# A change to a kernel

A Trainium2 kernel in raw Bass. Each change is traced through the code before it is run; then its result is given, and at the end why.

## The inputs

From the reference program:

~~~python
kernel_name = 'mk_prb_d1_jaxref_r4_5f0852'
~~~

The reference program's inputs, by name, type and shape:

~~~text
L0_attn_x: float32 [4, 512, 1024]
L0_attn_Wq: float32 [1024, 1024]
L0_attn_bq: float32 [1024]
L0_attn_Wk: float32 [1024, 1024]
L0_attn_bk: float32 [1024]
L0_attn_Wv: float32 [1024, 1024]
L0_attn_bv: float32 [1024]
L0_attn_Wo: float32 [1024, 1024]
L0_attn_bo: float32 [1024]
L0_ffn_gate_q: int32 [3584, 1024]
L0_ffn_gate_s: float32 [3584, 8]
L0_ffn_up_q: int32 [3584, 1024]
L0_ffn_up_s: float32 [3584, 8]
L0_ffn_down_q: int32 [1024, 3584]
L0_ffn_down_s: float32 [1024, 28]
~~~

## The kernel

This version passes the check below. Parts that the changes do not touch are left out, as marked.

~~~python
from contextlib import ExitStack
import numpy as np
import concourse.bass as bass
from concourse import mybir
F32 = mybir.dt.float32
F16 = mybir.dt.float16
I32 = mybir.dt.int32
ALU = mybir.AluOpType
ACT = mybir.ActivationFunctionType
AX_X = mybir.AxisListType.X
P = 128
HI, LO = 0, 1
BANK = 512
def build(nc, x_in, Wq, bq, Wk, bk, Wv, bv, Wo, bo, gate_q, gate_s, up_q, up_s, down_q, down_s, out):
    B, S, H = x_in.shape
    T = B * S
    KT = H // P
    DH = 32
    NH = H // DH
    TG = P // DH
    GROUPS = P // TG
    INTER = gate_q.shape[0]
    NI = INTER // P
    TT = T // P
    HALF = T // 2
    CHUNK = T // 4
    CT = CHUNK // P
    EPS = 1e-5
    THRESH = 0.001
    INV_SQRT_D = float(np.float32(1.0 / np.sqrt(DH)))
    W_SCALE = 64.0
    ROWS = 8
    W_UNSCALE = 1.0 / W_SCALE
# ... lines 34 to 36 left out
    ctx_dram = nc.dram_tensor("ctx_scratch", [TT, P, TG, 2, KT, GROUPS], F16).ap()
    xt_dram = nc.dram_tensor("xt_scratch", [TT, P, 2, KT, P], F16).ap()
    with ExitStack() as whole:
        def sem(name):
            return whole.enter_context(nc.semaphore(name))
        def sb(stack, name, shape, dt):
            return stack.enter_context(nc.sbuf_tensor(name, shape, dt))
# ... lines 44 to 46 left out
        psum = whole.enter_context(nc.psum_tensor("banks", [P, 8, BANK], F32))
        with ExitStack() as st:
            wt = sb(st, "wt", [P, 3, 2, KT, H], F16)
            bias_qkv = sb(st, "bias_qkv", [P, 3, H], F32)
            x_tile = sb(st, "x_tile", [P, H], F32)
# ... lines 52 to 57 left out
            with ExitStack() as s1:
                w_rows = sb(s1, "w_rows", [P, ROWS, H], F32)
            with ExitStack() as s2:
                turned = sb(s2, "turned", [P, 3, P * NH], F16)
                probs_t = sb(s2, "probs_t", [P, GROUPS * P], F16)
                stacks = sb(s2, "stacks", [P, 3, NH, 4 * DH], F16)
                s_c = sb(s2, "s_c", [P, GROUPS, DH], F32)
                p_c = sb(s2, "p_c", [P, GROUPS, DH], F32)
                p_stack = sb(s2, "p_stack", [P, GROUPS, 4, DH], F16)
                ctx_parts = sb(s2, "ctx_parts", [P, TG, 2, KT, GROUPS], F16)
        LOWER = 74 * 1024
        lower = sb(whole, "lower", [P, LOWER // 4], F32)
# ... lines 70 to 74 left out
        def carve(*wanted):
            at, views = 0, []
            for shape, dt in wanted:
                n = int(np.prod(shape))
                words = n // 2 if dt == F16 else n
                view = lower[:, at:at + words]
                view = view if dt == F32 else view.bitcast(dt)
                names = "abcde"[:len(shape)]
                views.append(view.rearrange(f"p ({' '.join(names)}) -> p {' '.join(names)}",
                                            **dict(zip(names[1:], shape[1:]))))
                at += words
            assert at * 4 <= LOWER
            return views
        wo_rows, ctx_a, wo_t, ctx_b = carve(((2, H), F32), ((CT * TG, 2, KT, GROUPS), F16),
                                            ((2, KT, H), F16), ((CT * TG, 2, KT, GROUPS), F16))
        ctx_t = (ctx_a, ctx_b)
        q_raw, q_16, gu_t, down_t, g_acc, u_acc, h_sb, h_parts, down_tmp = carve(
# ... lines 92 to 96 left out
        const_ready = sem("const_ready")
        w_loaded = [sem(f"w_loaded{k}") for k in range(ROWS)]
        w_turned = sem("w_turned")
        w_hi = sem("w_hi")
        w_lo = sem("w_lo")
        bias_loaded = [sem(f"bias_loaded{k}") for k in range(4)]
        bias_turned = sem("bias_turned")
# ... lines 104 to 115 left out
        unit_copied = sem("unit_copied")
# ... lines 117 to 154 left out
        h_hi = sem("h_hi")
        h_lo = sem("h_lo")
        down_done = sem("down_done")
        down_copied = sem("down_copied")
        down_added = sem("down_added")
        tail_done = sem("tail_done")
        tail_added = sem("tail_added")
        res_loaded = [sem(f"res_loaded{k}") for k in range(4)]
        y_stored = sem("y_stored")
        anchors = sem("anchors")
        def anchor(eng):
            eng.sem_inc(anchors, 1)
        block = whole.enter_context(nc.Block())
        GATE, UP, DOWN = 0, 1, 2
        Q, K, V = 0, 1, 2
        STEPS = [["S0"], ["S1"], ["S2"], ["S3"], ["X"], ["T4"], ["T5"], [], ["T6"], [], ["T7"], [], [], ["R0"],
                 ["R1"], ["R2"], ["R3", "V0"], ["V1"], [], ["V2"], ["V3"], [], [], []]
        QUARTERS = len(STEPS)
        STATS_AT, ROOT_AT, NORM_AT, SHIFT_AT, EXP_AT, MASK_AT, DIVIDE_AT, P_AT = 0, 2, 2, 3, 5, 7, 7, 8
        LAST_UNITS = (QUARTERS - 2) // 2
        def walk(eng, first, body):
            first()
            body(1)
            with eng.Fori(2, TT - 1) as i:
                body(i)
            body(TT - 1)
            body(TT)
        BATCH_AT = {17: 0, 19: 1, 21: 2, 23: 3}
        BIAS_AT = {10: 0, 13: 1, 15: 2}
        STATS_1, ROOT_1, NORM_1, X_1 = 10, 11, 12, 13
        def opening(weights, first_x, quarter, second_x):
            first_x()
            for w in range(ROWS):
                weights(w)
            for w in range(ROWS, 3 * KT):
                weights(w)
                quarter(w - ROWS)
                second_x(w)
            for s in range(3 * KT - ROWS, 3 * KT):
                quarter(s)
        def steps_of(i, s):
            for name in STEPS[s]:
                kind, n = name[0], int(name[1:] or 0)
                if kind == "X":
                    if not isinstance(i, int) or i + 1 < TT:
                        yield kind, n
                elif kind == "R":
                    if projects(i):
                        yield kind, n
                else:
                    yield kind, n
        def wo_half(part, n2):
            n, k = n2 // 2, 4 * (n2 % 2)
            return wo_t[:, part, k:k + 4, n * P:(n + 1) * P]
        def wo_bank():
            return psum[:, 1, :].rearrange("p (k r) -> p k r", r=P)
        def output_bank(n):
            return n % 2 if n > KT else 0
        def projects(i):
            return not (isinstance(i, int) and i == TT)
        def wait_pos(eng, s, value):
            if not isinstance(value, int) or value > 0:
                eng.wait_ge(s, value)
        BATCH_BANK = 2
        def pair(n):
            return psum[:, 4 + 2 * n:6 + 2 * n, :].rearrange("p b c -> p (b c)")
        bias_rows = s_c[:].rearrange("p g d -> p (g d)")
        def rows_landed(w):
            return sum(16 if n < 2 * KT else 16 * TG for n in range(w % ROWS, w + 1, ROWS))
        def weight_pair(w):
            n = (4, 6, 2)[w % 3]
            return psum[:, n:n + 2, :].rearrange("p b c -> p (b c)")
        def batch_bank(m):
            return psum[:, BATCH_BANK + m % 2, :].bitcast(F16)
        def s_pair(k):
            return k % 2
        def v_pair(k):
            return (k + 1) % 2
        def block_of(k, r):
            src = pair(v_pair(k)).rearrange("p (g r a b) -> p r b a g", r=TG, a=KT, b=TG)
            return src[r * DH:(r + 1) * DH, r, :, :, :]
        def context_block(k, r, part):
            return ctx_parts[r * DH:(r + 1) * DH, :, part, :, 8 * k:8 * k + 8]
        def unit_view(u):
            return unit32[:, u % 2, :].rearrange("p (h d) -> p h d", d=DH)
        def stack_view(u, part):
            mat, x0 = u // 2, (u % 2) * (NH // 2)
            places = ((0, 1) if part == HI else (2, 3)) if mat == 0 else ((0, 2) if part == HI else (1, 3))
            return [stacks[:, mat, x0:x0 + NH // 2, n * DH:(n + 1) * DH] for n in places]
        k_turns = turned[:, K, :].rearrange("p (x t) -> p x t", t=P)
        def batch_matrix(m):
            return Q if m < 4 else V
        def batch_dest(eng, j, m):
            if batch_matrix(m) == Q:
                wait_pos(eng, s_done, j * 4)
            else:
                wait_pos(eng, pv_done, j * 4)
            return turned[:, batch_matrix(m), :].rearrange("p (t x) -> p t x", x=NH)\
                [:, :, 8 * (m % 4):8 * (m % 4) + 8]
        def batch_source(m):
            return batch_bank(m).rearrange("p (x t) -> p t x", t=P)
        FIRST_DOWN = 16
        EARLY = 16 - FIRST_DOWN // 2
        def downs(t, idx):
            if idx % 2:
                return
            if idx >= FIRST_DOWN and has_prev(t):
                yield 1, (idx - FIRST_DOWN) // 2
            if idx < FIRST_DOWN and not (isinstance(t, int) and t < 2):
                yield 2, EARLY + idx // 2
        def by_dve(d):
            return d % 8 in (0, 2)
        def slow_rank(d):
            return sum(not by_dve(e) for e in range(d))
        SLOTS = []
        for unit in range(32):
# ... lines 271 to 273 left out
        GU_SLOT = {unit: n for n, (kind, unit) in enumerate(SLOTS) if kind == "gu"}
        DOWN_SLOT = {unit: n for n, (kind, unit) in enumerate(SLOTS) if kind == "down"}
        def in_use(t, slot):
            kind, unit = SLOTS[slot]
            return kind == "gu" or not isinstance(t, int) or t >= 2 or (t == 1 and unit >= FIRST_DOWN)
        def is_first(slot):
            kind, unit = SLOTS[slot]
            return kind == "gu" and unit // 2 % 8 == 0
        def units_made(t, slot):
            before = (0, 32)[t] if isinstance(t, int) and t < 2 else 36 * t - 6
            return before + sum(in_use(t, n) for n in range(slot + 1))
        def adds_made(t, slot):
            before = (0, 28)[t] if isinstance(t, int) and t < 2 else 32 * t - 6
            return before + sum(in_use(t, n) and not is_first(n) for n in range(slot + 1))
        def has_prev(t):
            return not (isinstance(t, int) and t == 0)
        def has_next(t):
            return not (isinstance(t, int) and t == NI - 1)
        OUT = -1
        LEAD = 11
        TAIL = [(NI - 2, d) for d in range(EARLY, 16)] + [(NI - 1, d) for d in range(LEAD)]
# ... lines 295 to 297 left out
        def by_pool(item):
            return item[1] % 3 == 1 if item[0] == OUT else item[1] in (1, 3, 6, 9, 11, 14)
        TAIL_FROM = 12 * (NI - 2) + 6
        TAIL_POOL = [item for item in TAIL if by_pool(item)]
        TAIL_FAST = [item for item in TAIL if not by_pool(item)]
        def made_by(items, half):
            return 1 + max(n for n, (t, d) in enumerate(items) if t == NI - 1 and d // 8 == half)
        CONV_GATE, CONV_DOWN, CONV_UP = 9, 25, 29
        HI_AT0, HI_AT1 = 3, 13
        SILU_AT = {19: 0, 27: 1}
        POOL_AT = {0: ("h", 0), 4: ("l", 0), 7: ("h", 1), 18: ("l", 1)}
        def gu_pair(n):
            return psum[:, 2 * n:2 * n + 2, :].rearrange("p b c -> p (b c)")
        def turned_weights(mat, t):
            if mat == DOWN:
                return down_t[:, :, :, :].rearrange("p a k o -> p (a k o)")[:, bass.ds((t % 2) * KT * P, KT * P)]
            return gu_t[:, mat, :, :].rearrange("p k o -> p (k o)")
        h_flat = h_parts.rearrange("p a b c d -> p (a b c d)")
        def h_part(t, half, part):
            return h_flat[:, bass.ds((t % 2) * (4 * HALF) + (half * 2 + part) * HALF, HALF)]
        def tiles(eng, body):
            body(0)
            body(1)
            with eng.Fori(2, NI - 1) as t:
                body(t)
            body(NI - 1)
        @block.tensor
        def _(pe):
            mm, turn = nc.tensor.matmul, nc.tensor.transpose
            pe.wait_ge(const_ready, 2)
            def weights(w):
                pe.wait_ge(w_loaded[w % ROWS], rows_landed(w))
                wait_pos(pe, w_hi, w - 2)
                wait_pos(pe, w_lo, w - 2)
                for k in range(KT):
                    last = turn(weight_pair(w)[:, k * P:(k + 1) * P], w_rows[:, w % ROWS, k * P:(k + 1) * P],
                                ident32[:])
                last.then_inc(w_turned, 1)
            def project(i, s):
                u, ks = s // 4, range(2 * (s % 4), 2 * (s % 4) + 2)
                if s == 0:
                    pe.wait_ge(x_turned, i * 16 + 16)
                if s % 4 == 0:
                    wait_pos(pe, unit_copied, i * 6 + (u - 1))
                for k in ks:
                    for n, (wp, xp) in enumerate(((HI, HI), (LO, HI), (HI, LO))):
                        at = (i % 2) * (2 * KT * P) + (xp * KT + k) * P
                        last = mm(psum[:, u % 2, :], xt_tile[:, :, :].rearrange("p a b -> p (a b)")[:, bass.ds(at, P)],
                                  wt[:, u // 2, wp, k, (u % 2) * BANK:(u % 2 + 1) * BANK],
                                  start=(k == 0 and n == 0), stop=(k == KT - 1 and n == 2))
                if s % 4 == 3:
                    last.then_inc(unit_done, 1)
            def batch(j, m):
                mat = batch_matrix(m)
                if m % 4 == 0:
                    pe.wait_ge(unit_lo, j * 6 + (2 * mat + 2))
                wait_pos(pe, batch_out[m % 2], j * 4 + m // 2)
                for n in range(8):
                    last = turn(batch_bank(m)[:, n * P:(n + 1) * P], stacks[:, mat, 8 * (m % 4) + n, :], ident16[:])
                last.then_inc(batch_done, 1)
            def scores(j, k):
                if k == 0:
                    pe.wait_ge(batch_out[0], j * 4 + 2)
                    pe.wait_ge(batch_out[1], j * 4 + 2)
                    pe.wait_ge(k_turned, j * 16 + 16)
                    wait_pos(pe, ctx_lo, j * 4)
                elif k >= 2:
                    pe.wait_ge(s_out, j * 4 + (k - 1))
                for n in range(8):
                    at = (8 * k + n) * P
                    last = mm(pair(s_pair(k))[:, n * P:(n + 1) * P], turned[:, Q, at:at + P],
                              k_turns[:, :, TG * (8 * k + n):TG * (8 * k + n + 1)], start=True, stop=True)
                last.then_inc(s_done, 1)
            def head_products(j, k):
                if k == 0:
                    pe.wait_ge(batch_out[0], j * 4 + 4)
                    pe.wait_ge(batch_out[1], j * 4 + 4)
                    pe.wait_ge(s_out, j * 4 + 4)
                elif k >= 2:
                    pe.wait_ge(ctx_lo, j * 4 + (k - 1))
                pe.wait_ge(p_turned[k], j * 16 + 16)
                for n in range(8):
                    at = (8 * k + n) * P
                    last = mm(pair(v_pair(k))[:, n * P:(n + 1) * P], turned[:, V, at:at + P],
                              probs_t[:, at:at + P], start=True, stop=True)
                last.then_inc(pv_done, 1)
            def first_quarter(s):
                pe.wait_ge(w_hi, 4 * (s // 4) + 4)
                pe.wait_ge(w_lo, 4 * (s // 4) + 4)
                project(0, s)
                if s in BATCH_AT:
                    pe.wait_ge(w_hi, 3 * KT)
                    pe.wait_ge(w_lo, 3 * KT)
                    batch(0, BATCH_AT[s])
            def turn_wo(n2):
                n, half = n2 // 2, n2 % 2
                pe.wait_ge(wo_loaded[n % 2], 16 * (n // 2 + 1))
                if n2 == 0:
                    pe.wait_ge(unit_copied, TT * 6)
                else:
                    pe.wait_ge(wo_hi, n2)
                    pe.wait_ge(wo_lo, n2)
                for k in range(4):
                    last = turn(psum[:, 1, k * P:(k + 1) * P],
                                wo_rows[:, n % 2, (4 * half + k) * P:(4 * half + k + 1) * P], ident32[:])
                last.then_inc(wo_turned, 1)
            def output_unit(n, ks):
                c, ho = n // KT, n % KT
                if ks[0] == 0:
                    if n < KT:
                        pe.wait_ge(wo_hi, 2 * n + 2)
                        pe.wait_ge(wo_lo, 2 * n + 2)
                    if ho == 0:
                        pe.wait_ge(ctx_loaded[c % 2], 16 * (c // 2 + 1))
                    if n and n != KT + 1:
                        pe.wait_ge(proj_out, n if n <= KT else n - 1)
                for k in ks:
                    for m, (wp, cp) in enumerate(((HI, HI), (HI, LO), (LO, HI))):
                        last = mm(psum[:, output_bank(n), :], wo_t[:, wp, k, ho * P:(ho + 1) * P],
                                  ctx_t[c % 2][:, :, cp, k, :], start=(k == 0 and m == 0),
# ... lines 418 to 438 left out
            def first_tile():
                opening(weights, lambda: None, first_quarter, lambda w: None)
# ... lines 441 to 443 left out
            def pair_free(t, slot):
                tile_of, before = (t, slot - 3) if slot >= 3 else (t - 1, slot + 33)
                if slot < 3 and not has_prev(t):
                    return
                if not in_use(tile_of, before):
                    before -= 3
                if is_first(before):
                    unit = SLOTS[before][1]
                    pe.wait_ge(gu_first, tile_of * 4 + (2 * (unit // 16) + unit % 2 + 1))
                else:
                    pe.wait_ge(gu_added, adds_made(tile_of, before))
            def gate_up(t, idx):
                mat, g, half = idx // 16, idx // 2 % 8, idx % 2
                slot = GU_SLOT[idx]
                if idx in (0, 16):
                    pe.wait_ge(q_ready[mat], 16 * t + 16)
                pair_free(t, slot)
                for c in range(2):
                    for part in (HI, LO):
                        last = mm(psum[:, 2 * (slot % 3) + c, :], gu_t[:, mat, g, :],
                                  xt[:, (2 * half + c) * CT:(2 * half + c + 1) * CT, part, g, :],
                                  start=(part == HI), stop=(part == LO))
                last.then_inc(gu_done, 1)
            def down_fast(t, back, idx, d):
                slot = DOWN_SLOT[idx]
                down_operands(t - back, d)
                pair_free(t, slot)
                down_half(2 * (slot % 3), t - back, d, 0)
                down_half(2 * (slot % 3) + 1, t - back, d, 1).then_inc(gu_done, 1)
            def down_operands(t, d):
                if d == 0:
                    pe.wait_ge(q_ready[DOWN], 16 * t + 16)
                if d % 8 == 0:
                    pe.wait_ge(h_lo, t * 2 + (d // 8 + 1))
            def down_half(bank, t, d, c):
                half, ho = d // 8, d % 8
                weights = down_t[:, :, :, :].rearrange("p a k o -> p (a k o)")
                for part in (HI, LO):
                    at = (t % 2) * (4 * HALF) + ((half * 2 + part) * HALF + c * BANK)
                    last = mm(psum[:, bank, :], weights[:, bass.ds((t % 2) * (KT * P) + ho * P, P)],
                              h_flat[:, bass.ds(at, BANK)], start=(part == HI), stop=(part == LO))
                return last
            def down(t, d, n):
                down_operands(t, d)
                for c in range(2):
                    wait_pos(pe, down_copied, 2 * n + (c - 1))
                    down_half(6 + c, t, d, c).then_inc(down_done, 1)
# ... lines 491 to 493 left out
            def tile(t):
                for idx in range(32):
                    gate_up(t, idx)
                    for back, d in downs(t, idx):
                        if by_dve(d):
                            down_fast(t, back, idx, d)
                        else:
                            down(t - back, d, 12 * (t - back) + slow_rank(d))
# ... lines 502 to 504 left out
            def turn_out(u, pair_at, done, halves):
                for k in range(KT):
                    last = turn(psum[:, pair_at + k // 4, (k % 4) * P:(k % 4 + 1) * P],
                                acc[:, u // 8, k, (u % 8) * P:(u % 8 + 1) * P], ident32[:])
                    if k == KT - 1 or (halves and k == KT // 2 - 1):
                        last.then_inc(done, 1)
            for t, d in TAIL:
                pool_n = TAIL_FROM + slow
                if t == OUT and d % 8 == 0:
                    pe.wait_ge(down_added, 2 + TAIL_FROM + made_by(TAIL_POOL, d // 8))
                    pe.wait_ge(tail_added, made_by(TAIL_FAST, d // 8))
                if by_pool((t, d)):
                    if t == OUT:
                        pe.wait_ge(down_copied, 2 * pool_n)
                        turn_out(d, 6, down_done, True)
                    else:
                        down(t, d, pool_n)
                    slow += 1
                else:
                    if fast < 3:
                        pe.wait_ge(gu_added, adds_made(NI - 1, 33 + fast))
                    else:
                        pe.wait_ge(tail_added, fast - 2)
                    if t == OUT:
                        turn_out(d, 2 * (fast % 3), tail_done, False)
                    else:
                        down_operands(t, d)
                        down_half(2 * (fast % 3), t, d, 0)
                        down_half(2 * (fast % 3) + 1, t, d, 1).then_inc(tail_done, 1)
                    fast += 1
        @block.scalar
        def _(act):
            run = nc.scalar.activation
            def weights(w):
                act.wait_ge(w_turned, w + 1)
                run(wt[:, w // KT, HI, :, (w % KT) * P:(w % KT + 1) * P],
                    weight_pair(w).rearrange("p (k r) -> p k r", r=P), ACT.Copy,
                    scale=W_SCALE).then_inc(w_hi, 1)
            def root(i):
                act.wait_ge(ln_var, i + 1)
                run(ln_small[:, 3:4], ln_small[:, 2:3], ACT.Sqrt).then_inc(ln_std, 1)
            def x_part(i):
                act.wait_ge(xn_ready, i + 1)
                wait_pos(act, x_turned, i * 16)
                run(x_parts[:, HI, :], x_tile[:], ACT.Copy).then_inc(x_hi, 1)
            def unit_part(i, u):
                act.wait_ge(unit_copied, i * 6 + (u + 1))
                if u // 2 == K:
                    wait_pos(act, k_turned, i * 16)
                elif not isinstance(i, int) or i:
                    act.wait_ge(batch_done, i * 8 + (2 * (u // 2) - 4))
                dst, src = stack_view(u, HI), unit_view(u)
                for n in range(2):
                    last = run(dst[n], src, ACT.Copy)
                last.then_inc(unit_hi, 1)
            def batch_copy(j, m):
                act.wait_ge(batch_done, j * 8 + (m + 1))
                dst = batch_dest(act, j, m)
                run(dst, batch_source(m), ACT.Copy).then_inc(batch_out[0], 1)
            def scores_out(j, k):
                act.wait_ge(s_done, j * 4 + (k + 1))
                if k == 0:
                    wait_pos(act, mask_done, j)
                src = pair(s_pair(k)).rearrange("p (g h r) -> p g r h", r=TG, h=NH)
                for r in range(TG):
                    last = run(s_c[r * DH:(r + 1) * DH, 8 * k:8 * k + 8, :],
                               src[r * DH:(r + 1) * DH, :, r, :], ACT.Copy, scale=INV_SQRT_D)
                last.then_inc(s_out, 1)
            def exponentials(j):
                act.wait_ge(shifted, j + 1)
                run(p_c[:], p_c[:], ACT.Exp).then_inc(exp_done, 1)
            def prob_hi(j, q):
                if q == 0:
                    act.wait_ge(norm_done, j + 1)
                wait_pos(act, p_turned[q], j * 16)
                for n in range(2):
                    last = run(p_stack[:, 8 * q:8 * q + 8, n, :], p_c[:, 8 * q:8 * q + 8, :], ACT.Copy)
                last.then_inc(p_hi, 1)
            def head_products_hi(j, k):
                act.wait_ge(pv_done, j * 4 + (k + 1))
                if k == 0:
                    wait_pos(act, ctx_stored, j * 64)
                for r in range(TG):
                    last = run(context_block(k, r, HI), block_of(k, r), ACT.Copy)
                last.then_inc(ctx_hi, 1)
            def wo_part(n2):
                act.wait_ge(wo_turned, n2 + 1)
                if n2 == 0:
                    act.wait_ge(bias_loaded[3], 16)
                    act.wait_ge(unit_done, 6 * TT)
                run(wo_half(HI, n2), wo_bank(), ACT.Copy, scale=W_SCALE).then_inc(wo_hi, 1)
            def output_out(n):
                c, ho = n // KT, n % KT
                act.wait_ge(proj_done, n + 1)
                run(acc[:, c // 2, ho, (c % 2) * CHUNK:(c % 2 + 1) * CHUNK]
                    .rearrange("p (t g r) -> p t g r", g=GROUPS, r=TG),
                    psum[:, output_bank(n), :].rearrange("p (t r g) -> p t g r", r=TG, g=GROUPS), ACT.Identity,
                    bias=bias_o[:, ho:ho + 1], scale=W_UNSCALE).then_inc(proj_out, 1)
            def tile_2(i):
                for s in range(QUARTERS):
# ... lines 605 to 630 left out
            def first_quarter(s):
                if s % 4 == 0 and s:
                    unit_part(0, s // 4 - 1)
                if BATCH_AT.get(s, 1) % 2 == 0:
                    batch_copy(0, BATCH_AT[s])
                if s == QUARTERS - 1:
                    unit_part(0, 5)
            def second_x(w):
                if w == ROOT_1:
                    root(1)
                if w == X_1:
                    x_part(1)
            def first_tile():
                opening(weights, lambda: x_part(0), first_quarter, second_x)
            walk(act, first_tile, tile_2)
            def conv(mat, t):
                act.wait_ge(q_loaded[mat], t * 16 + 16)
                wait_pos(act, q_ready[mat], 16 * t)
                run(q_16[:, mat, :], q_raw[:, mat, :], ACT.Copy).then_inc(q_conv[mat], 1)
            act.wait_ge(xt_stored, 16 * TT)
            act.wait_ge(ctx_lo, TT * 4)
# ... lines 652 to 657 left out
            def first_group(t, mat, half):
                acc_of, scale = (g_acc, gate_scale) if mat == GATE else (u_acc, up_scale)
                act.wait_ge(gu_done, units_made(t, GU_SLOT[16 * mat + half]))
                if mat == UP:
                    wait_pos(act, h_done, t * 2 + (half - 1))
                else:
                    wait_pos(act, silu_done, t * 2 + (half - 1))
                anchor(act)
                run(acc_of[:, half, :], gu_pair(GU_SLOT[16 * mat + half] % 3), ACT.Copy,
                    scale=scale[:, :, :].rearrange("p t k -> p (t k)")[:, bass.ds(t * KT, 1)]).then_inc(gu_first, 1)
            def silu(t, half):
                act.wait_ge(gu_added, adds_made(t, GU_SLOT[14 + half]))
                wait_pos(act, h_lo, t * 2 + (half - 1))
                wait_pos(act, h_hi, t * 2 + (half - 1))
                run(h_sb[:, half, :], g_acc[:, half, :], ACT.Silu).then_inc(silu_done, 1)
            def hidden_hi(t, half):
                act.wait_ge(h_done, t * 2 + (half + 1))
                run(h_part(t, half, HI), h_sb[:, half, :], ACT.Copy).then_inc(h_hi, 1)
            def down_copy(t, d, n):
                scale = 1.0
                if not (isinstance(t, int) and t == OUT):
                    scale = down_scale[:, :, :].rearrange("p h t -> p (h t)")[:, bass.ds(t + (d % 8) * NI, 1)]
                act.wait_ge(down_added, n + 1)
                buffer = (n if isinstance(n, int) else slow_rank(d)) % 2
                for c in range(2):
                    act.wait_ge(down_done, 2 * n + (c + 1))
                    anchor(act)
                    run(down_tmp[:, buffer, c * BANK:(c + 1) * BANK], psum[:, 6 + c, :], ACT.Copy, scale=scale)\
                        .then_inc(down_copied, 1)
            def tile(t):
# ... lines 688 to 703 left out
            tiles(act, tile)
            for n, (t, d) in enumerate(TAIL_POOL):
                if n in (1, 3):
                    hidden_hi(NI - 1, n // 2)
                down_copy(t, d, TAIL_FROM + n)
        @block.vector
        def _(dve):
            v = nc.vector
            def layer_stats(i):
                dve.wait_ge(x_loaded, i * 16 + 16)
                for c in range(2):
                    v.bn_stats(stats[:, c, :], x_tile[:, c * 512:(c + 1) * 512]).then_inc(ln_stats, 1)
                dve.wait_ge(ln_stats, i * 2 + 2)
                anchor(dve)
                v.bn_aggr(ln_small[:, 0:2], stats[:, :, :]).then_inc(ln_mv, 1)
                dve.wait_ge(ln_mv, i + 1)
                v.tensor_scalar(ln_small[:, 2:3], ln_small[:, 1:2], EPS, None, ALU.add).then_inc(ln_var, 1)
            def layer_norm(i):
                dve.wait_ge(ln_std, i + 1)
                v.reciprocal(ln_small[:, 4:5], ln_small[:, 3:4]).then_inc(ln_rstd, 1)
                dve.wait_ge(ln_rstd, i + 1)
                v.tensor_scalar(x_tile[:], x_tile[:], ln_small[:, 0:1], ln_small[:, 4:5],
                                ALU.subtract, ALU.mult).then_inc(xn_ready, 1)
            def x_part(i):
                dve.wait_ge(x_hi, i + 1)
                v.tensor_tensor(x_parts[:, LO, :], x_tile[:], x_parts[:, HI, :], ALU.subtract).then_inc(x_lo, 1)
            def weights(w):
                at = slice((w % KT) * P, (w % KT + 1) * P)
                dve.wait_ge(w_hi, w + 1)
                v.scalar_tensor_tensor(out=wt[:, w // KT, LO, :, at],
                                       in0=weight_pair(w).rearrange("p (k r) -> p k r", r=P), scalar=W_SCALE,
                                       in1=wt[:, w // KT, HI, :, at], op0=ALU.mult,
                                       op1=ALU.subtract).then_inc(w_lo, 1)
            def unit_copy(i, u):
                dve.wait_ge(unit_done, i * 6 + (u + 1))
                wait_pos(dve, unit_lo, i * 6 + (u - 1))
                v.scalar_tensor_tensor(out=unit32[:, u % 2, :], in0=psum[:, u % 2, :], scalar=W_UNSCALE,
                                       in1=bias_qkv[:, u // 2, (u % 2) * BANK:(u % 2 + 1) * BANK],
                                       op0=ALU.mult, op1=ALU.add).then_inc(unit_copied, 1)
            def batch_copy(j, m):
                dve.wait_ge(batch_done, j * 8 + (m + 1))
                dst = batch_dest(dve, j, m)
                v.tensor_copy(dst, batch_source(m)).then_inc(batch_out[1], 1)
            def over_heads(ap):
                return ap.rearrange("p (g a) -> p g a", a=1).broadcast_to((P, GROUPS, DH))
            def softmax_shift(j):
                dve.wait_ge(s_out, j * 4 + 4)
                v.tensor_reduce(sums[:, 0, :], s_c[:], AX_X, ALU.max).then_inc(row_max, 1)
                dve.wait_ge(row_max, j + 1)
                wait_pos(dve, p_lo, j * 4)
                v.tensor_tensor(p_c[:], s_c[:], over_heads(sums[:, 0, :]), ALU.subtract).then_inc(shifted, 1)
            def softmax_mask(j):
                dve.wait_ge(exp_done, j + 1)
                v.scalar_tensor_tensor(out=p_c[:], in0=s_c[:], scalar=THRESH, in1=p_c[:],
                                       op0=ALU.is_gt, op1=ALU.mult).then_inc(mask_done, 1)
                dve.wait_ge(mask_done, j + 1)
                v.tensor_reduce(sums[:, 1, :], p_c[:], AX_X, ALU.add).then_inc(sum_done, 1)
            def softmax_divide(j):
                dve.wait_ge(sum_done, j + 1)
                v.reciprocal(sums[:, 2, :], sums[:, 1, :]).then_inc(recip_done, 1)
                dve.wait_ge(recip_done, j + 1)
                v.tensor_tensor(p_c[:], p_c[:], over_heads(sums[:, 2, :]), ALU.mult).then_inc(norm_done, 1)
            def head_products_lo(j, k):
                dve.wait_ge(ctx_hi, j * 4 + (k + 1))
                for r in range(TG):
                    last = v.tensor_tensor(context_block(k, r, LO), block_of(k, r), context_block(k, r, HI),
                                           ALU.subtract)
                last.then_inc(ctx_lo, 1)
            def wo_part(n2):
                dve.wait_ge(wo_hi, n2 + 1)
                v.scalar_tensor_tensor(out=wo_half(LO, n2), in0=wo_bank(), scalar=W_SCALE, in1=wo_half(HI, n2),
                                       op0=ALU.mult, op1=ALU.subtract).then_inc(wo_lo, 1)
            def tile_2(i):
                more = not isinstance(i, int) or i + 1 < TT
# ... lines 778 to 803 left out
            def first_quarter(s):
                if s in (4, 12):
                    dve.wait_ge(bias_loaded[s // 8], 16)
                if s == 20:
                    dve.wait_ge(bias_turned, 1)
                if s % 4 == 0 and s:
                    unit_copy(0, s // 4 - 1)
                if s == QUARTERS - 1:
                    unit_copy(0, 5)
                if BATCH_AT.get(s, 0) % 2:
                    batch_copy(0, BATCH_AT[s])
            def second_x(w):
                if w == STATS_1:
                    layer_stats(1)
                if w == NORM_1:
                    layer_norm(1)
                if w == X_1:
                    x_part(1)
            def first_tile():
                opening(weights, lambda: x_part(0), first_quarter, second_x)
            walk(dve, first_tile, tile_2)
            dve.wait_ge(scales_loaded, 3 * 16)
            def add_group(t, idx):
                mat, g, half = idx // 16, idx // 2 % 8, idx % 2
                acc_of, scale = (g_acc, gate_scale) if mat == GATE else (u_acc, up_scale)
                slot = GU_SLOT[idx]
                dve.wait_ge(gu_done, units_made(t, slot))
# ... lines 831 to 834 left out
                v.scalar_tensor_tensor(
                    out=acc_of[:, half, :], in0=gu_pair(slot % 3),
                    scalar=scale[:, :, :].rearrange("p t k -> p (t k)")[:, bass.ds(t * KT + g, 1)],
                    in1=acc_of[:, half, :], op0=ALU.mult, op1=ALU.add).then_inc(gu_added, 1)
            def hidden(t, half):
                dve.wait_ge(silu_done, t * 2 + (half + 1))
                dve.wait_ge(gu_added, adds_made(t, GU_SLOT[30 + half]))
                v.tensor_tensor(h_sb[:, half, :], h_sb[:, half, :], u_acc[:, half, :], ALU.mult).then_inc(h_done, 1)
            def hidden_lo(t, half):
                dve.wait_ge(h_hi, t * 2 + (half + 1))
                v.tensor_tensor(h_part(t, half, LO), h_sb[:, half, :], h_part(t, half, HI), ALU.subtract)\
                    .then_inc(h_lo, 1)
            def add_fast(t, back, idx, d):
                slot, half, ho = DOWN_SLOT[idx], d // 8, d % 8
                dve.wait_ge(gu_done, units_made(t, slot))
                if not isinstance(t, int) or t - back > 0:
                    dve.wait_ge(gu_added, adds_made(t - 1, slot))
                v.scalar_tensor_tensor(
                    out=acc[:, half, ho, :], in0=gu_pair(slot % 3),
                    scalar=down_scale[:, :, :].rearrange("p h t -> p (h t)")[:, bass.ds(t + (ho * NI - back), 1)],
                    in1=acc[:, half, ho, :], op0=ALU.mult, op1=ALU.add).then_inc(gu_added, 1)
            def tile(t):
                for idx in range(32):
                    if idx // 2 % 8:
                        add_group(t, idx)
                    for back, d in downs(t, idx):
                        if by_dve(d):
                            add_fast(t, back, idx, d)
# ... lines 863 to 866 left out
            for n, (t, d) in enumerate(TAIL_FAST):
# ... lines 868 to 873 left out
                else:
# ... lines 875 to 877 left out
                    v.scalar_tensor_tensor(
                        out=acc[:, half, ho, :], in0=gu_pair(n % 3), scalar=down_scale[:, ho, t:t + 1],
                        in1=acc[:, half, ho, :], op0=ALU.mult, op1=ALU.add).then_inc(tail_added, 1)
        @block.gpsimd
        def _(pool):
# ... lines 883 to 889 left out
            def lo_part(dst, src, hi):
                return g.tensor_tensor(dst, src, hi, ALU.subtract)
            def unit_part(i, u):
                pool.wait_ge(unit_hi, i * 6 + (u + 1))
                src, hi = unit_view(u), stack_view(u, HI)
                for n in range(2):
                    last = lo_part(stack_view(u, LO)[n], src, hi[n])
                last.then_inc(unit_lo, 1)
            def prob_lo(j, q):
                pool.wait_ge(p_hi, j * 4 + (q + 1))
                at = slice(8 * q, 8 * q + 8)
                for n in range(2):
                    last = lo_part(p_stack[:, at, 2 + n, :], p_c[:, at, :], p_stack[:, at, n, :])
                last.then_inc(p_lo, 1)
            def tile_2(i):
                for s in range(QUARTERS):
                    if s == P_AT:
                        for q in range(4):
                            prob_lo(i - 1, q)
                    if s % 4 == 3 and projects(i):
                        unit_part(i, s // 4)
            def first_units():
                for u in range(6):
                    unit_part(0, u)
                    if u == 1:
                        pool.wait_ge(bias_loaded[V], 16)
                        g.tensor_copy(bias_qkv[:, V, :].rearrange("p (d h) -> p d h", h=NH),
                                      bias_rows.rearrange("p (h d) -> p d h", d=DH)).then_inc(bias_turned, 1)
            walk(pool, first_units, tile_2)
            pool.sem_inc(down_added, 2)
            def add_down(at, half, ho):
                pool.wait_ge(down_copied, at * 2 + 2)
                pool.wait_ge(down_added, at + 1)
                buffer = (at if isinstance(at, int) else slow_rank(8 * half + ho)) % 2
                g.tensor_tensor(acc[:, half, ho, :], acc[:, half, ho, :], down_tmp[:, buffer, :],
                                ALU.add).then_inc(down_added, 1)
            def hidden(t, half):
                pool.wait_ge(silu_done, t * 2 + (half + 1))
                pool.wait_ge(gu_added, adds_made(t, GU_SLOT[30 + half]))
                g.tensor_tensor(h_sb[:, half, :], h_sb[:, half, :], u_acc[:, half, :], ALU.mult).then_inc(h_done, 1)
            def hidden_lo(t, half):
                pool.wait_ge(h_hi, t * 2 + (half + 1))
                g.tensor_tensor(h_part(t, half, LO), h_sb[:, half, :], h_part(t, half, HI), ALU.subtract)\
                    .then_inc(h_lo, 1)
            def tile(t):
                for idx in range(32):
                    for back, d in downs(t, idx):
                        if not by_dve(d):
                            add_down(12 * (t - back) + slow_rank(d), d // 8, d % 8)
                    if idx in POOL_AT and has_prev(t):
                        kind, half = POOL_AT[idx]
                        if kind == "h":
                            hidden(t - 1, half)
                        else:
                            hidden_lo(t - 1, half)
            tiles(pool, tile)
            for n, (t, d) in enumerate(TAIL_POOL):
                at = TAIL_FROM + n
                if t == OUT:
                    pool.wait_ge(down_copied, at * 2 + 2)
                    pool.wait_ge(res_loaded[d // 4], 16)
                    g.tensor_tensor(x_res[:, d, :], x_res[:, d, :], down_tmp[:, at % 2, :], ALU.add)\
                        .then_inc(down_added, 1)
                else:
                    add_down(at, d // 8, d % 8)
        @block.sync
        def _(sp):
            sp.dma_start(x_tile[:], x_rows[0:P, :]).then_inc(x_loaded, 16)
            def load_w(w):
                if w >= ROWS:
                    sp.wait_ge(w_turned, w - ROWS + 1)
                if w < 2 * KT:
                    sp.dma_start(w_rows[:, w % ROWS, :], (Wq, Wk)[w // KT][(w % KT) * P:(w % KT + 1) * P, :])\
                        .then_inc(w_loaded[w % ROWS], 16)
                else:
                    by_dim = Wv.rearrange("(h d) k -> d h k", d=DH)
                    for n in range(TG):
                        sp.dma_start(w_rows[n * NH:(n + 1) * NH, w % ROWS, :], by_dim[(w % KT) * TG + n, :, :])\
                            .then_inc(w_loaded[w % ROWS], 16)
            def load_x(i):
                sp.wait_ge(x_lo, i)
                sp.dma_start(x_tile[:], x_rows[bass.ds(i * P, P), :]).then_inc(x_loaded, 16)
            def xt_slot(i):
                return xt_tile[:, :, :].rearrange("p a b -> p (a b)")[:, bass.ds((i % 2) * (2 * KT * P), 2 * KT * P)]
            def turn_x(i):
                sp.wait_ge(x_lo, i + 1)
                anchor(sp)
                if not isinstance(i, int) or i > 1:
                    sp.wait_ge(xt_stored, i * 16 - 16)
                    anchor(sp)
                    sp.wait_ge(unit_done, i * 6 - 6)
                    anchor(sp)
                sp.dma_start_transpose(xt_slot(i).rearrange("p (n t) -> p n t", t=P),
                                       x_parts[:, :, :].rearrange("p a b -> p (a b)")).then_inc(x_turned, 16)
            def store_xt(i):
                sp.wait_ge(x_turned, i * 16 + 16)
                anchor(sp)
                src = xt_slot(i)
                sp.dma_start(xt_dram.rearrange("t p a k c -> t p (a k c)")[bass.ds(i, 1), :, :]
                             .rearrange("t p c -> (t p) c"), src).then_inc(xt_stored, 16)
            for w in range(ROWS):
                load_w(w)
            turn_x(0)
            load_x(1)
            for w in range(ROWS, 3 * KT):
                load_w(w)
                if w in BIAS_AT:
                    n = BIAS_AT[w]
                    sp.dma_start((bias_qkv[:, Q, :], bias_qkv[:, K, :], bias_rows)[n],
                                 (bq, bk, bv)[n].rearrange("(a n) -> a n", a=1).broadcast_to((P, H)))\
                        .then_inc(bias_loaded[n], 16)
                if w == X_1 + ROWS:
                    turn_x(1)
            sp.dma_start(bias_o[:], bo.rearrange("(g p) -> p g", p=P),
                         allow_slow_non_contiguous=True).then_inc(bias_loaded[3], 16)
            def store_context(j):
                sp.wait_ge(ctx_lo, j * 4 + 4)
                anchor(sp)
                tile = ctx_dram.rearrange("t p r a k g -> t p (r a k g)")[bass.ds(j, 1), :, :]\
                    .rearrange("t (b d) (r c) -> (t d) b r c", d=DH, r=TG)
                for r in range(TG):
                    sp.dma_start(tile[:, :, r, :], ctx_parts[r * DH:(r + 1) * DH, :, :, :, :]
                                 .rearrange("p b a k g -> p b (a k g)")).then_inc(ctx_stored, 16)
            def turn_k(i):
                if isinstance(i, int) and i == 0:
                    sp.wait_ge(w_turned, 3 * KT)
                sp.wait_ge(unit_lo, i * 6 + (2 * K + 2))
                anchor(sp)
                wait_pos(sp, s_done, i * 4)
                anchor(sp)
                sp.dma_start_transpose(k_turns, stacks[:, K, :, :].rearrange("p x c -> p (x c)"))\
                    .then_inc(k_turned, 16)
            def turn_probs(j, q):
                sp.wait_ge(p_lo, j * 4 + (q + 1))
                if q == 0:
                    anchor(sp)
                    wait_pos(sp, pv_done, j * 4)
                anchor(sp)
                at = slice(8 * q, 8 * q + 8)
                sp.dma_start_transpose(probs_t[:, :].rearrange("p (g c) -> p g c", c=P)[:, at, :],
                                       p_stack[:, at, :, :].rearrange("p g n h -> p (g n h)"))\
                    .then_inc(p_turned[q], 16)
            def load_context(c):
                sp.dma_start(ctx_t[c % 2].rearrange("p (t r) a k g -> p t (r a k g)", r=TG),
                             ctx_dram[c * CT:(c + 1) * CT].rearrange("t p r a k g -> p t (r a k g)"))\
                    .then_inc(ctx_loaded[c % 2], 16)
            def load_wo(n):
                if n >= 2:
                    sp.wait_ge(wo_turned, 2 * (n - 1))
                sp.dma_start(wo_rows[:, n % 2, :], Wo[n * P:(n + 1) * P, :]).then_inc(wo_loaded[n % 2], 16)
# ... lines 1040 to 1064 left out
            def first_tile():
                store_xt(0)
                turn_k(0)
                store_xt(1)
# ... lines 1069 to 1084 left out
            def load_q(mat, t):
                wait_pos(sp, q_conv[mat], t)
                anchor(sp)
                if mat == DOWN:
                    sp.dma_start(q_raw[:, DOWN, :].rearrange("p (h i) -> p h i", i=P),
                                 down_q[:, bass.ds(t * P, P)].rearrange("(h p) i -> p h i", p=P))\
                        .then_inc(q_loaded[mat], 16)
                else:
                    src = gate_q if mat == GATE else up_q
                    sp.dma_start(q_raw[:, mat, :], src[bass.ds(t * P, P), :]).then_inc(q_loaded[mat], 16)
# ... lines 1095 to 1112 left out
            def tile(t):
                load_q(GATE, t + 1)
                load_q(UP, t + 1)
                turn_q(GATE, t + 1)
                turn_q(DOWN, t)
                load_q(DOWN, t + 1)
                turn_q(UP, t + 1)
# ... lines 1120 to 1136 left out
_INS = ["L0_attn_x", "L0_attn_Wq", "L0_attn_bq", "L0_attn_Wk", "L0_attn_bk", "L0_attn_Wv", "L0_attn_bv",
        "L0_attn_Wo", "L0_attn_bo", "L0_ffn_gate_q", "L0_ffn_gate_s", "L0_ffn_up_q", "L0_ffn_up_s",
        "L0_ffn_down_q", "L0_ffn_down_s"]
_OUTS = [((4, 512, 1024), "float32")]
def kernel(**inputs):
# ... lines 1142 to 1147 left out
    for name in _INS:
        a = _np.ascontiguousarray(inputs[name])
        arrays[f"in_{name}_dram"] = a
        args.append(nc.dram_tensor(f"in_{name}_dram", a.shape, _mybir.dt.from_np(a.dtype), kind="ExternalInput").ap())
    for i, (shape, dtype) in enumerate(_OUTS):
        dt = _mybir.dt.from_np(_np.dtype(dtype))
        args.append(nc.dram_tensor(f"out_{i}_dram", shape, dt, kind="ExternalOutput").ap())
# ... lines 1155 to 1159 left out
~~~

## The check

Each version is built for the chip and then run in the instruction-level simulator with its race detector on. The run must end, and the outputs must be finite and agree with the reference within bounds. A version can fail by a data race, a semaphore race, a deadlock, NaN or inf, wrong values, a read of memory that it has not written, or a refusal by the build. The simulator fills memory that was never written with NaN and refuses most reads of bytes that still belong to an earlier tile.

## Change 1, to the kernel above

~~~diff
--- before.py
+++ after.py
@@ -220,10 +220,18 @@
             return psum[:, 4 + 2 * n:6 + 2 * n, :].rearrange("p b c -> p (b c)")
         bias_rows = s_c[:].rearrange("p g d -> p (g d)")
         def rows_landed(w):
-            return sum(16 if n < 2 * KT else 16 * TG for n in range(w % ROWS, w + 1, ROWS))
+            return 16 * (w // ROWS + 1)
         def weight_pair(w):
             n = (4, 6, 2)[w % 3]
             return psum[:, n:n + 2, :].rearrange("p b c -> p (b c)")
+        def weight_source(w):
+            return weight_pair(w).rearrange("p (k h d) -> p k h d", h=TG, d=DH)
+        def weight_place(w, part):
+            place = wt[:, w // KT, part, :, :]
+            at = slice((w % KT) * TG, (w % KT + 1) * TG)
+            if w // KT == V:
+                return place.rearrange("p k (d h) -> p k h d", h=NH)[:, :, at, :]
+            return place.rearrange("p k (h d) -> p k h d", d=DH)[:, :, at, :]
         def batch_bank(m):
             return psum[:, BATCH_BANK + m % 2, :].bitcast(F16)
         def s_pair(k):
@@ -537,9 +545,7 @@
             run = nc.scalar.activation
             def weights(w):
                 act.wait_ge(w_turned, w + 1)
-                run(wt[:, w // KT, HI, :, (w % KT) * P:(w % KT + 1) * P],
-                    weight_pair(w).rearrange("p (k r) -> p k r", r=P), ACT.Copy,
-                    scale=W_SCALE).then_inc(w_hi, 1)
+                run(weight_place(w, HI), weight_source(w), ACT.Copy, scale=W_SCALE).then_inc(w_hi, 1)
             def root(i):
                 act.wait_ge(ln_var, i + 1)
                 run(ln_small[:, 3:4], ln_small[:, 2:3], ACT.Sqrt).then_inc(ln_std, 1)
@@ -728,12 +734,13 @@
                 dve.wait_ge(x_hi, i + 1)
                 v.tensor_tensor(x_parts[:, LO, :], x_tile[:], x_parts[:, HI, :], ALU.subtract).then_inc(x_lo, 1)
             def weights(w):
-                at = slice((w % KT) * P, (w % KT + 1) * P)
                 dve.wait_ge(w_hi, w + 1)
-                v.scalar_tensor_tensor(out=wt[:, w // KT, LO, :, at],
-                                       in0=weight_pair(w).rearrange("p (k r) -> p k r", r=P), scalar=W_SCALE,
-                                       in1=wt[:, w // KT, HI, :, at], op0=ALU.mult,
-                                       op1=ALU.subtract).then_inc(w_lo, 1)
+                for at in ([slice(0, TG)] if w // KT != V else [slice(n, n + 1) for n in range(TG)]):
+                    last = v.scalar_tensor_tensor(out=weight_place(w, LO)[:, :, at, :],
+                                                  in0=weight_source(w)[:, :, at, :], scalar=W_SCALE,
+                                                  in1=weight_place(w, HI)[:, :, at, :], op0=ALU.mult,
+                                                  op1=ALU.subtract)
+                last.then_inc(w_lo, 1)
             def unit_copy(i, u):
                 dve.wait_ge(unit_done, i * 6 + (u + 1))
                 wait_pos(dve, unit_lo, i * 6 + (u - 1))
@@ -958,14 +965,8 @@
             def load_w(w):
                 if w >= ROWS:
                     sp.wait_ge(w_turned, w - ROWS + 1)
-                if w < 2 * KT:
-                    sp.dma_start(w_rows[:, w % ROWS, :], (Wq, Wk)[w // KT][(w % KT) * P:(w % KT + 1) * P, :])\
-                        .then_inc(w_loaded[w % ROWS], 16)
-                else:
-                    by_dim = Wv.rearrange("(h d) k -> d h k", d=DH)
-                    for n in range(TG):
-                        sp.dma_start(w_rows[n * NH:(n + 1) * NH, w % ROWS, :], by_dim[(w % KT) * TG + n, :, :])\
-                            .then_inc(w_loaded[w % ROWS], 16)
+                sp.dma_start(w_rows[:, w % ROWS, :], (Wq, Wk, Wv)[w // KT][(w % KT) * P:(w % KT + 1) * P, :])\
+                    .then_inc(w_loaded[w % ROWS], 16)
             def load_x(i):
                 sp.wait_ge(x_lo, i)
                 sp.dma_start(x_tile[:], x_rows[bass.ds(i * P, P), :]).then_inc(x_loaded, 16)
~~~

### Trace

1. The diff, hunk by hunk.
 - `rows_landed(w)` becomes `16 * (w // ROWS + 1)`: the threshold on `w_loaded[w % ROWS]`.
 - `weight_source` and `weight_place` are new: 4-D views of the PSUM bank pair (banks 4-5, 6-7 or 2-3) and of `wt`.
 - ACT `weights(w)`: same copy, now into `weight_place(w, HI)`; it increments `w_hi`.
 - DVE `weights(w)`: one instruction for Q and K, four for V, each with one `h`; the last increments `w_lo`.
 - SP `load_w`: Wv rows arrive in natural order by one DMA, where four strided DMAs stood.
 - Untouched: PE `first_quarter`, `project`, `opening`.

2. Load counts. KT = 8, ROWS = 8, so w runs 0..23 and each slot is used three times. Slot 0 takes w = 0, 8, 16, each adding 16, so the thresholds are 16, 32, 48, equal to `16 * (w // 8 + 1)`. Slot 7 takes 7, 15, 23 with the same numbers. Reuse of a slot is held by `sp.wait_ge(w_turned, w - ROWS + 1)`, which stays. With the next load of a slot issued only after the PE used the earlier one, no two DMAs in flight share a semaphore. Closed.

3. Are V's values placed in the right columns? The former load put `by_dim[(w % KT) * TG + n]` at rows n*32+h, so column 128*(w%8) + 32n + h held dimension d = 4*(w%8)+n of head h: column = d*32 + h. The new rows of block w are 128*(w%8) + 32*hl + d, that is head 4*(w%8)+hl. `weight_source` splits the 128 columns as h = 4, d = 32, and `weight_place` opens `wt` as `(d h)` with h = 4*(w%8)+hl, again column d*32 + h. The final layout matches, and `bias_turned` still produces (d h). Values close once all blocks are in.

4. Are the operands legal? The ACT destination for V is partition, k = 8 (step 1024), h = 4 (step 1), d = 32 (step 32): three free dims, partition from dim 0. The source has the shape [P, 8, 4, 32]. The DVE V pieces are [P, 8, 1, 32], with one PSUM input and one SBUF input, and an SBUF output in F16. For Q and K the h and d dims are adjacent and contiguous. PSUM is only read here, and one PSUM input respects the VectorE limit. No operand printed breaks a rule.

5. Are four DVE instructions covered by one increment? They write disjoint columns, and none reads another's output; HI was finished before `dve.wait_ge(w_hi, w + 1)` passed. The Trainium skill's PSUM page calls VectorE's queue strict FIFO, and the increment sits on the last instruction. The PE reuses the bank pair after `w_lo`. This closes.

6. The set of columns that one block fills has changed, so the readers of `wt` need checking. Formerly V block 16 filled columns 0..127, block 19 filled 384..511, and block 23 filled 896..1023. Now block 16 fills columns d*32 + 0..3 for all d, and block 23 fills d*32 + 28..31 for all d. Each block spans both halves of the row.
 Reader: `project(0, s)` with u = s // 4 reads `wt[:, u // 2, wp, k, (u % 2) * BANK:(u % 2 + 1) * BANK]`. For s = 16, u = 4: V, columns 0..511, k = 0, 1, both HI and LO. Those 512 columns now come from all eight blocks 16..23.
 Guard: `pe.wait_ge(w_hi, 4 * (s // 4) + 4)` and the same on `w_lo`. At s = 16 both thresholds are 20, which covers blocks 0..19. Under the old layout these were exactly the needed blocks; now 20..23 are missing.

7. For Q and K the columns per block are unchanged: s = 0 waits for 4 and reads blocks 0..3; s = 8 waits for 12 and reads K blocks 8..11; s = 15 waits for 16. These close. Only V is affected.

8. Does anything else on the PE order blocks 20..23 before s = 16? The PE order in `opening` is weights 0..7, then weights(w), quarter(w-8) for w = 8..23, then quarters 16..23.
 - weights(23) waits `w_hi` and `w_lo` at 21: blocks up to 20 are written. Blocks 21, 22, 23 remain.
 - quarter(15) waits 16 only.
 - `project(0, 16)` also has `wait_pos(pe, unit_copied, i * 6 + (u - 1))` = 3: units 0..2. On the DVE, `unit_copy(0, 2)` is issued at s = 12, inside the trip w = 20, after DVE weights(20). That again implies block 20 and no more.
 - `x_turned` is waited at s = 0 only.
 - The wait for `3 * KT` = 24 stands in `first_quarter` under `if s in BATCH_AT`, whose first s is 17, and it follows `project(0, s)`. So projections 16 and 17 are both issued before it.
 Therefore blocks 21..23 of V are written by ACT and DVE with no order against the PE reads at s = 16 and 17.

9. Would timing hide it? PE weights(23) can begin as soon as DVE finished block 20. Then the DVE still has blocks 21, 22 and 23 with four instructions each, while the PE has eight transposes, six matmuls of quarter 15, and then quarter 16. Block 23's LO is the last in a chain after its own transposes and HI copy, so the read likely comes early. In that case the first pass also meets bytes of `wt` not yet written. Either way the pair of accesses is unordered on every schedule.

10. Other places: u = 5 (s = 20..23) reads columns 512..1023 and waits 24, so it is whole. Later tiles run after the 24-wait at s = 17 on the same queue. Lines of `tile_2` are partly left out, but they come later.

11. Weighing. Placement, counts and operands close. The fault is `project(0, 16)` and `project(0, 17)` reading V columns from blocks 21..23 behind a wait of 20, where at best 21 is implied. No schedule supplies the missing edge, so a race report on `wt` between the PE's reads and the ACT and DVE writes is forecast; a read of unwritten bytes is the nearby alternative if the simulator stops at the read.

Verdict before the run: it fails with a data race (chance of passing: 4 in 100).

### Result

The version failed with a data race.

~~~text
RaceCondition: Single-core race (core 0)
READ(wt) without proper synchronization with prior op WRITE(wt) which is Activation instruction #32, but this READ is only synchronized with Activation instructions through #29.
Prior Instruction I-4215 : ACT Activation wait:S[w_turned]>=22 out=[dt.float16@wt_set+32788:[[49152, 128], [1024, 8], [1, 4], [32, 32]]] in=[dt.float32@banks_set+2048:[[4096, 128], [1, 1024]], 0, 64, 0] func=ActivationFunctionType.Copy  update:S[w_hi]++1
Current Instruction I-445 :  PE Matmult wait:S[unit_copied]>=3 out=[dt.float32@banks_set:[[4096, 128], [1, 512]]] in=[dt.float16@wt_set+32768:[[49152, 128], [1, 512]], dt.float16@xt_tile_set:[[4096, 128], [1, 128]]] start_tensor_calc=True stop_tensor_calc=False tile_size=(128, 128) tile_position=(0, 0) 
  F
~~~

## Trying a fix

Steps 6 and 8 found this: I-445, with `unit_copied` >= 3, is quarter 16's read of `wt`, and I-4215, at +32788, writes V block 21. A repair must make both first-tile V units wait for all 24 blocks; `first_quarter` holds those thresholds.

~~~diff
--- before.py
+++ after.py
@@ -391,6 +391,7 @@
                 last.then_inc(pv_done, 1)
             def first_quarter(s):
-                pe.wait_ge(w_hi, 4 * (s // 4) + 4)
-                pe.wait_ge(w_lo, 4 * (s // 4) + 4)
+                blocks = 3 * KT if s // 4 >= 2 * V else 4 * (s // 4) + 4
+                pe.wait_ge(w_hi, blocks)
+                pe.wait_ge(w_lo, blocks)
                 project(0, s)
                 if s in BATCH_AT:
~~~

From s = 16 both waits ask for 24, so every V column is written before it is read; Q and K keep their thresholds. The new wait closes no cycle: the PE issues weights(23) before quarter 16, and ACT and DVE issue theirs before their own quarter 15. What remains is a hidden fault in the interleaved V writes, whose placement and operands were traced without one. Chance of passing: 92 in 100.

The patched version passed the check.

The pass confirms that a wait for all 24 blocks before quarter 16 supplies the missing order, without deadlock; the patched version was not run on a chip. The patch cures the fault and keeps the whole change. It ends the overlap of quarters 16 and 17 with the writing of V blocks 21 to 23, which the new layout cannot allow. The waits for `3 * KT` under `if s in BATCH_AT` are now redundant and could go.

## Why change 1 failed

A wait on a count orders a read after the writes counted and whatever is ordered before them; any other block that fills the slice read needs an order of its own. In the passing kernel V blocks 16..19 filled exactly columns 0..511, so 20 sufficed at s = 16. A chip would be exposed too: by the Trainium skill's architecture overview engines synchronize only through semaphores, and unsynced access is a real hazard. Whether its output would be wrong was not tested.

The trace in hindsight. Steps 6 and 8 decided it, and they hold: the column footprint of a V block changed while the wait of 20 stayed, and no earlier PE wait reached past block 20. The result settles the doubt in steps 9 and 11: the race on `wt` is reported, not a read of unwritten bytes. The patched version's pass also bears out steps 2 to 5 on load counts, placement, operands and the single increment, as far as the check sees them. The deciding steps rested on no left-out lines.

To carry over. When a change alters which bytes a producer's block fills, recount for each reader which blocks fill its slice, and compare that with what its own waits and the earlier waits on its queue guarantee, even if the reader's lines are unchanged.
